# A change to a kernel

A Trainium2 kernel in raw Bass. Each change is traced through the code before it is run; then its result is given, and at the end why.

## The inputs

From the reference program:

~~~python
kernel_name = 'mk_seq_postln_d2_jaxref_r8_4e1522'
~~~

The reference program's inputs, by name, type and shape:

~~~text
L0_attn_x: float32 [8, 256, 128]
L0_attn_W_qkv: float32 [384, 128]
L0_attn_b_qkv: float32 [384]
L0_attn_W_out: float32 [128, 128]
L0_attn_b_out: float32 [128]
L0_ffn_gate_W: float32 [128, 8]
L0_ffn_gate_b: float32 [8]
L0_ffn_W1: float32 [8, 128, 256]
L0_ffn_b1: float32 [8, 256]
L0_ffn_W2: float32 [8, 256, 128]
L0_ffn_b2: float32 [8, 128]
L0_ffn_ln_gamma: float32 [128]
L0_ffn_ln_beta: float32 [128]
L1_attn_wg_w: float32 [128, 128]
L1_attn_wg_b: float32 [128]
L1_attn_wq_w: float32 [128, 128]
L1_attn_wq_b: float32 [128]
L1_attn_wk_w: float32 [128, 128]
L1_attn_wk_b: float32 [128]
L1_attn_wv_w: float32 [128, 128]
L1_attn_wv_b: float32 [128]
L1_attn_out_w: float32 [128, 128]
L1_attn_out_b: float32 [128]
L1_ffn_gate_w: float32 [128, 8]
L1_ffn_w1: float32 [8, 128, 256]
L1_ffn_b1: float32 [8, 256]
L1_ffn_w2: float32 [8, 256, 128]
L1_ffn_b2: float32 [8, 128]
L1_ffn_ln_g: float32 [8, 128]
L1_ffn_ln_b: float32 [8, 128]
~~~

## The kernel

This version passes the check below. Parts that the changes do not touch are left out, as marked.

~~~python
from contextlib import ExitStack
import concourse.bass as bass
from concourse import mybir
F32 = mybir.dt.float32
F32R = mybir.dt.float32r
U32 = mybir.dt.uint32
ALU = mybir.AluOpType
ACT = mybir.ActivationFunctionType
AX_X = mybir.AxisListType.X
P = 128
D = 128
HEADS = 16
DH = D // HEADS
EXPERTS = 8
HID = 256
# ... lines 16 to 19 left out
SEQS = 8
T = 256
TT = T // P
# ... lines 23 to 27 left out
INFO = 32
LN_EPS = 1e-5
LN_EPS_EXPERT = 1e-6
NINF = EXPERTS * HID + D
# ... lines 32 to 37 left out
def build(nc, xT, xtok, pack_a, pack_b, row_a, row_b, lnb, info, w1a, w2a, w1b, w2b, out):
    with ExitStack() as ctx:
# ... lines 40 to 48 left out
        for tile, names in ((packA, PACK_A), (packB, PACK_B), (rowA, ROW_A), (rowB, ROW_B)):
            at = 0
            for name, n in names:
                part[name] = tile[:, at:at + n]
                at += n
# ... lines 54 to 60 left out
        Lng = part["lng"].rearrange("p (e d) -> p e d", e=EXPERTS)
        Lnb = sb("Lnb", [EXPERTS, D])
        W1H = [sb(f"W1H{n}", [P, EXPERTS, HID], F32R) for n in range(2)]
# ... lines 64 to 66 left out
        infoW = sb("infoW", [INFO, NINF], F32R)
# ... lines 68 to 88 left out
        x1f = sb("x1f", [P, T])
# ... lines 90 to 101 left out
        rm = sb("rm", [INFO, 2, T], F32R)
# ... lines 103 to 105 left out
        x2f = sb("x2f", [P, T])
        x2H = sb("x2H", [P, T], F32R)
        x2L = sb("x2L", [P, T], F32R)
        eo = sb("eo", [P, 2, T])
# ... lines 110 to 129 left out
        mvC = sb("mvC", [P, TT, 2])
        rsC = sb("rsC", [P, TT])
# ... lines 132 to 147 left out
        V = sb("V", [P, TT, EXPERTS, D])
# ... lines 149 to 155 left out
        aD = sb("aD", [P, TT * EXPERTS])
        cD = sb("cD", [P, TT * EXPERTS])
# ... lines 158 to 162 left out
        rawW = V[:].rearrange("p t e d -> p (t e d)")
# ... lines 164 to 169 left out
        AoT, rdD, Ao, uq = x2f, den, ng, eo[:, 1]
        HIGH = [W1H[0][:], W2H[0][:], W1H[1][:], W2H[1][:]]
        LOW = [W1L[0][:], W2L[0][:], W1L[1][:], W2L[1][:]]
        for weights in (HIGH, LOW):
            for k in range(4):
                weights[k] = weights[k].rearrange("p a b -> p (a b)" if k % 2 == 0 else "p a b c -> p (a b c)")
        SA = [bank(f"SA{n}") for n in range(2)]
        SB = [bank(f"SB{n}") for n in range(2)]
        PA = bank("PA")
        Z = [bank(f"Z{n}") for n in range(2)]
        MI = bank("MI")
        stacks = nc.dram_tensor("stacks", [2, QD, PIECES, 32, T], F32)
        q_stack, k_stack = stacks[0], stacks[1]
# ... lines 183 to 189 stand in the diff
                ("q_shifted", 2), ("exp_psum", HEADS), ("exp_done", HEADS), ("pv_psum", G),
                ("o_copied", 2), ("o_psum", TT), ("o_inverse", TT), ("o_done", TT), ("oT_psum", 1),
                ("oT_done", 1), ("attn_psum", 1), ("attn_norm", 6), ("attn_power", 1), ("x1_done", TT),
                ("x1T_psum", 1), ("x1T_high", 2), ("x1T_low", 1), ("gate0_psum", 1), ("pick0", 13),
                ("gate0_exp", 1), ("value0", 3), ("route_psum", 1), ("route_done", 1),
                ("hid0_psum", 2 * EXPERTS), ("hid0_high", 2 * EXPERTS), ("hid0_low", 2 * EXPERTS - POOLED), ("hid0_low_pool", POOLED), ("hid0_relu", POOLED),
                ("out0_psum", 2 * EXPERTS), ("out0_copied", 2), ("boosted", 3), ("out0T_psum", 1),
                ("moe0_norm", 18), ("moe0_power", 2), ("xbet_done", 1), ("x2_done", TT),
                ("x2T_psum", 1), ("x2T_done", 1), ("q1_psum", 1), ("kvg_psum", TT), ("q1_min", 1),
                ("q1_exp", 2), ("q1_done", 1), ("kvg_done", TT), ("k1_min", 1), ("kg_exp", 2),
                ("k1_done", 1), ("kv_psum", 1), ("kv_blocks", 2), ("lin_psum", 1),
                ("lin_gated", 5), ("linT_psum", 1), ("linT_done", 1), ("xob_done", 1),
                ("linout_psum", 1), ("lin_norm", 6), ("lin_power", 1), ("x3_done", TT),
# ... lines 203 to 207 left out
                ("out1_copied", EXPERTS), ("out1T_psum", PAIRS), ("expert_sum", 2 * PAIRS), ("expert_norm", 23), ("expert_power", 1),
                ("expert_scaled", TT * EXPERTS), ("expert_gamma", TT), ("beta_psum", 1),
                ("expert_total", TT), ("last_norm", 7), ("last_power", 1), ("res_done", TT),
# ... lines 211 to 213 left out
        def count(name, b, step):
            value = b * per_sequence[name] + step
            return max(value, 0) if isinstance(value, int) else value
        def has(b):
            return not isinstance(b, int) or 0 <= b < SEQS
        def only(t, turn):
            return isinstance(t, int) and t == turn
# ... lines 221 to 238 left out
        def _(sp):
# ... lines 240 to 268 left out
            sp.wait_ge(sem["filled"], 1)
            sp.dma_start(q_stack[:, PIECES - 1].rearrange("i (a b) t -> i a (b t)", a=8),
                         Km[0:32, QD - 1].rearrange("p g t -> p (g t)").bitcast(F32)).then_inc(sem["stack_filled"], 16)
            sp.dma_start(k_stack[:, PIECES - 1].rearrange("i (a b) t -> i a (b t)", a=8),
                         Mx[0:32].rearrange("p g a b -> p (g a b)")).then_inc(sem["stack_filled"], 16)
            sp.wait_ge(sem["stack_filled"], 16 * 2)
            sp.wait_ge(sem["km_cleared"], 1)
# ... lines 276 to 288 left out
            with sp.Fori(2, SEQS - 2) as t:
# ... lines 290 to 292 left out
            for b in range(SEQS - 4, SEQS):
                store(b)
            sp.wait_ge(sem["stored"], 16 * SEQS)
        @block.gpsimd
        def _(pool):
            pool.memset(Mx[:].rearrange("p g a b -> p (g a b)"), 1.0).then_inc(sem["cleared"], 1)
            pool.wait_ge(sem["cleared"], 1)
            pool.memset(Km[:, QD - 1].rearrange("p g t -> p (g t)").bitcast(F32), 0.0).then_inc(sem["filled"], 1)
            pool.memset(Km[:, 0:QD - 1].rearrange("p i g t -> p (i g t)").bitcast(F32),
                        0.0).then_inc(sem["km_cleared"], 1)
            pool.memset(Vst[:].rearrange("p a b c -> p (a b c)"), 0.0).then_inc(sem["cleared"], 1)
            pool.memset(route[:].rearrange("p a b c -> p (a b c)"), 0.0).then_inc(sem["cleared"], 1)
            pool.wait_ge(sem["cleared"], 3)
            pool.memset(Vst[:, :, :, DH:DH + 1], 1.0).then_inc(sem["filled"], 1)
            pool.memset(route[:, :, :, 16:18], 1.0).then_inc(sem["filled"], 1)
            pool.memset(mhalf[:], -0.5).then_inc(sem["filled"], 1)
            pool.memset(KVG[:, :, 3 * D:3 * D + 2], 1.0).then_inc(sem["filled"], 1)
            pool.wait_ge(sem["stack_filled"], 16 * 2)
            pool.memset(Mx[:].rearrange("p g a b -> p (g a b)"), 0.0).then_inc(sem["filled"], 1)
            def split_low(k):
                pool.wait_ge(sem["raw_high"], k + 1)
                pool.tensor_tensor(LOW[k], rawW, HIGH[k].bitcast(F32), ALU.subtract).then_inc(sem["raw_split"], 1)
            def gelu_low(b, e):
                pool.wait_ge(sem["hid1_high"], count("hid1_high", b, e + 1))
                pool.tensor_tensor(hL[:, e % HRING], gf[:, e % GRING], hH[:, e % HRING].bitcast(F32),
                                   ALU.subtract).then_inc(sem["hid1_low_pool"], 1)
            def relu_low(b, n):
                k = n // 2
                pool.wait_ge(sem["hid0_high"], count("hid0_high", b, n + 1))
                pool.tensor_tensor(hL[:, n % HRING], gf[:, k % GRING], hH[:, n % HRING].bitcast(F32),
# ... lines 323 to 328 stand in the diff
                    split_low(0)
                    pool.wait_ge(sem["consts"], 16 * 2)
                if has(a):
                    pool.wait_ge(sem["x_in"], count("x_in", a, 32))
                    pool.wait_ge(sem["x1_done"], count("x1_done", a - 1, TT))
                    pool.tensor_tensor(xb[:], xto[:], Bo[:, None, :].broadcast_to([P, TT, D]),
                                       ALU.add).then_inc(sem["xb_done"], 1)
                if only(t, -1):
                    split_low(1)
                    split_low(2)
                if has(l):
                    pool.wait_ge(sem["x2_done"], count("x2_done", l, TT))
                    pool.wait_ge(sem["x3_done"], count("x3_done", l - 1, TT))
                    pool.tensor_tensor(xob[:], x2[:], Bout[:, None, :].broadcast_to([P, TT, D]),
                                       ALU.add).then_inc(sem["xob_done"], 1)
                if has(m):
                    relu_low(m, 1)
                    pool.wait_ge(sem["x1_done"], count("x1_done", m, TT))
                    pool.wait_ge(sem["x2_done"], count("x2_done", m - 1, TT))
                    pool.tensor_tensor(xbet[:], x1[:], Bet0[:, None, :].broadcast_to([P, TT, D]),
                                       ALU.add).then_inc(sem["xbet_done"], 1)
                if has(z):
                    pool.wait_ge(sem["expert_norm"], count("expert_norm", z, 21))
                    power(rsD[:], vrD[:], "expert_power")
                if has(m):
                    relu_low(m, 3)
# ... lines 355 to 361 stand in the diff
                        pool.tensor_scalar(V[:, tt, e], V[:, tt, e], aD[:, n:n + 1], cD[:, n:n + 1],
                                           ALU.mult, ALU.add).then_inc(sem["expert_scaled"], 1)
                elif has(m):
                    relu_low(m, 5)
# ... lines 366 to 378 stand in the diff
                if has(m):
                    pool.wait_ge(sem["moe0_norm"], count("moe0_norm", m, 9))
                    pool.wait_ge(sem["moe0_norm"], count("moe0_norm", m - 1, 11))
                    power(rsB[:, 0], mvB[:, 0, :, 1], "moe0_power")
                if has(l):
                    gelu_low(l, 1)
                if has(a):
                    pool.wait_ge(sem["attn_norm"], count("attn_norm", a, 6))
                    pool.wait_ge(sem["x1_done"], count("x1_done", a - 1, TT))
                    power(rsA[:], mvA[:, :, 1], "attn_power")
                if has(m):
                    pool.wait_ge(sem["moe0_norm"], count("moe0_norm", m, 18))
                    pool.wait_ge(sem["x2_done"], count("x2_done", m - 1, TT))
                    power(rsB[:, 1], mvB[:, 1, :, 1], "moe0_power")
# ... lines 393 to 397 left out
            with pool.Fori(2, SEQS - 2) as t:
                turn(t)
            for t in range(SEQS - 2, SEQS + 2):
                turn(t)
        @block.scalar
        def _(act):
            def qk_high(b):
                act.wait_ge(sem["qk_psum"], count("qk_psum", b, 1))
                act.wait_ge(sem["stack_out"], count("stack_out", b - 1, 16 * 6))
                for a in range(2):
                    act.activation(qkH[:, a], MI[:, a * T:(a + 1) * T], ACT.Identity,
# ... lines 409 to 422 left out
            def relu_high(b, n):
                act.wait_ge(sem["hid0_psum"], count("hid0_psum", b, n + 1))
# ... lines 425 to 427 left out
                        act.wait_ge(sem["hid0_low_pool"], count("hid0_low_pool", b, k - GRING + 1))
                    else:
                        low, step = low1(EXPERTS - GRING + k)
                        act.wait_ge(sem[low], count(low, b - 2, step))
                    act.activation(gf[:, k % GRING], Z[n % 2][:], ACT.Relu).then_inc(sem["hid0_relu"], 1)
                    act.wait_ge(sem["hid0_relu"], count("hid0_relu", b, k + 1))
                if n >= HRING:
                    act.wait_ge(sem["out0_psum"], count("out0_psum", b, n - HRING + 1))
                else:
                    act.wait_ge(sem["out1_psum"], count("out1_psum", b - 2, EXPERTS - HRING + n + 1))
                if by_pool(n):
                    act.activation(hH[:, n % HRING], gf[:, k % GRING], ACT.Identity).then_inc(sem["hid0_high"], 1)
                else:
                    act.activation(hH[:, n % HRING], Z[n % 2][:], ACT.Relu).then_inc(sem["hid0_high"], 1)
            def out_copy(b, r):
                act.wait_ge(sem["out0_psum"], count("out0_psum", b, (r + 1) * EXPERTS))
                act.wait_ge(sem["out0T_psum"], count("out0T_psum", b - 1, 1))
                act.activation(eo[:, r], MI[:, 0:T], ACT.Identity).then_inc(sem["out0_copied"], 1)
            def gelu(b, e):
                act.wait_ge(sem["hid1_psum"], count("hid1_psum", b, e + 1))
                if e >= GRING:
                    low, step = low1(e - GRING)
                    act.wait_ge(sem[low], count(low, b, step))
                elif has(b + 1):
                    act.wait_ge(sem["hid0_low_pool"], count("hid0_low_pool", b + 1, POOLED))
                else:
                    low, step = low1(EXPERTS - GRING + e)
                    act.wait_ge(sem[low], count(low, b - 1, step))
                for hh in range(HH):
                    act.activation(gf[:, e % GRING, hh * T:(hh + 1) * T], Z[e % 2][:, hh * T:(hh + 1) * T],
                                   ACT.Gelu, bias=B1b[:, e, hh:hh + 1]).then_inc(sem["hid1_gelu"], 1)
            def gelu_high(b, e):
# ... lines 460 to 462 left out
                elif has(b + 1):
                    act.wait_ge(sem["out0_psum"], count("out0_psum", b + 1, 2 * EXPERTS - HRING + e + 1))
# ... lines 465 to 467 left out
            def out1_copy(b, e):
                act.wait_ge(sem["out1_psum"], count("out1_psum", b, e + 1))
                if e >= 4:
                    act.wait_ge(sem["out1T_psum"], count("out1T_psum", b, e // 2 - 1))
                elif has(b + 2):
                    act.wait_ge(sem["o_psum"], count("o_psum", b + 2, TT))
                else:
                    act.wait_ge(sem["out1T_psum"], count("out1T_psum", b - 1, PAIRS - 1 + e // 2))
                act.activation(oT1[:, e // 2 % 2, (e % 2) * T:(e % 2 + 1) * T], SA[e % 2][:, 0:T], ACT.Identity,
                               bias=B2t[:, e:e + 1]).then_inc(sem["out1_copied"], 1)
            def attn_out(b):
                act.wait_ge(sem["oT_psum"], count("oT_psum", b, 1))
                act.wait_ge(sem["attn_psum"], count("attn_psum", b - 1, 1))
# ... lines 481 to 487 stand in the diff
            def router0_route(b):
                act.wait_ge(sem["route_psum"], count("route_psum", b, 1))
                act.wait_ge(sem["out0_psum"], count("out0_psum", b - 1, 2 * EXPERTS))
                act.activation(both(rm[:]), PA[0:INFO, :], ACT.Identity).then_inc(sem["route_done"], 1)
            def router0_exp(b):
                act.wait_ge(sem["pick0"], count("pick0", b, 6))
                act.wait_ge(sem["value0"], count("value0", b - 1, 3))
                act.activation(both(e0[:]), both(dl0[:]), ACT.Exp).then_inc(sem["gate0_exp"], 1)
            def lin_copy(b):
                act.wait_ge(sem["x2T_psum"], count("x2T_psum", b, 1))
                act.wait_ge(sem["linout_psum"], count("linout_psum", b - 1, 1))
                act.activation(xcf[:], SB[0][:, 0:T], ACT.Identity).then_inc(sem["x2T_done"], 1)
            def lin_queries(b):
# ... lines 501 to 520 left out
            def weights(b):
                act.wait_ge(sem["weightsT_psum"], count("weightsT_psum", b, 1))
                act.wait_ge(sem["beta_psum"], count("beta_psum", b - 1, 1))
                act.activation(wET[:], MI[0:EXPERTS, 0:T], ACT.Identity).then_inc(sem["weightsT_done"], 1)
# ... lines 525 to 527 left out
            def turn(t):
# ... lines 529 to 531 left out
                for e in range(EXPERTS):
# ... lines 533 to 541 left out
                    if only(t, -1) and e == 0:
                        split_high(1)
                        split_high(2)
                    if only(t, 0) and e == 4:
# ... lines 546 to 548 left out
                if only(t, -1):
# ... lines 550 to 599 left out
            act.activation(infoW[:], infoRaw, ACT.Identity).then_inc(sem["info_high"], 1)
            split_high(0)
            act.wait_ge(sem["info_split"], 1)
            for t in range(-1, 2):
                turn(t)
            with act.Fori(2, SEQS - 2) as t:
                turn(t)
            for t in range(SEQS - 2, SEQS + 2):
                turn(t)
        @block.tensor
        def _(pe):
            def project(b):
# ... lines 612 to 616 left out
                for a in range(2):
                    last = pe.matmul(MI[:, a * T:(a + 1) * T], Wqk[:, a], xTs[:], start=True, stop=True)
                last.then_inc(sem["qk_psum"], 1)
            def project_values(b):
                pe.wait_ge(sem["qk_low"], count("qk_low", b, 2))
                for tt in range(TT):
                    last = pe.matmul(MI[:, tt * D:(tt + 1) * D], xTs[:, tt * P:(tt + 1) * P], Wv,
# ... lines 624 to 637 left out
            def negmax(b, j):
                pe.wait_ge(sem["negmax"], count("negmax", b, 3 * j + 3))
                pe.wait_ge(sem["max_done"], count("max_done", b, (11, HEADS)[j]))
                for g in (2 * j, 2 * j + 1):
                    for tt in range(TT):
                        at = (g % 2) * T + tt * P
                        last = pe.transpose(SA[j][:, at:at + P], Mx[:, g, tt], idn)
# ... lines 645 to 694 left out
            def router0_gate(b):
                pe.wait_ge(sem["x1T_high"], count("x1T_high", b, 2))
                pe.wait_ge(sem["x1T_low"], count("x1T_low", b, 1))
                for tt in range(TT):
                    last = pe.matmul(PA[:, tt * EXPERTS:(tt + 1) * EXPERTS], x1f[:, tt * P:(tt + 1) * P], G0w,
                                     start=True, stop=True)
                last.then_inc(sem["gate0_psum"], 1)
            def router0_route(b):
                pe.wait_ge(sem["pick0"], count("pick0", b, 13))
                for r in range(2):
                    for tt in range(TT):
                        at = r * T + tt * P
                        last = pe.transpose(PA[0:INFO, at:at + P], route[:, tt, r], idn)
                last.then_inc(sem["route_psum"], 1)
            def hidden0(b, n):
                r, e = divmod(n, EXPERTS)
                if n == 0:
                    pe.wait_ge(sem["x1T_high"], count("x1T_high", b, 2))
# ... lines 713 to 719 stand in the diff
                else:
                    pe.wait_ge(sem["hid1_gelu"], count("hid1_gelu", b - 2, 2 * (EXPERTS - 2 + n) + 2))
                high, rest = ((x1H, x1L), (x2H, x2L))[r]
                for hh in range(HH):
# ... lines 724 to 733 stand in the diff
                o = MI[:, 0:T]
                if n == 0:
                    pe.wait_ge(sem["last_norm"], count("last_norm", b - 2, 1))
                    if has(b + 1):
                        pe.wait_ge(sem["v_done"], count("v_done", b + 1, 2))
                if e == 0:
                    if r == 1:
                        pe.wait_ge(sem["out0_copied"], count("out0_copied", b, 1))
                    pe.matmul(o, infoW[:, EXPERTS * HID:NINF], rm[:, r], start=True, stop=False)
                low, step = low0(n)
                pe.wait_ge(sem[low], count(low, b, step))
                for hh in range(HH):
                    h_high = hH[:, n % HRING, hh * T:(hh + 1) * T]
                    h_low = hL[:, n % HRING, hh * T:(hh + 1) * T]
                    pe.matmul(o, W2H[0][:, e, hh], h_high, start=False, stop=False)
                    pe.matmul(o, W2H[0][:, e, hh], h_low, start=False, stop=False)
                    last = pe.matmul(o, W2L[0][:, e, hh], h_high, start=False,
                                     stop=(e == EXPERTS - 1 and hh == HH - 1))
                last.then_inc(sem["out0_psum"], 1)
            def moe0_turns(b):
                pe.wait_ge(sem["out0_copied"], count("out0_copied", b, 2))
                for r in range(2):
                    for tt in range(TT):
                        at = (r * TT + tt) * D
                        last = pe.transpose(MI[:, at:at + D], eo[:, r, tt * P:(tt + 1) * P], idn)
                last.then_inc(sem["out0T_psum"], 1)
# ... lines 760 to 802 left out
            def router1_in(b):
                pe.wait_ge(sem["x3_done"], count("x3_done", b, TT))
# ... lines 805 to 816 left out
            def weights(b):
# ... lines 818 to 822 left out
                else:
                    pe.wait_ge(sem["last_norm"], count("last_norm", b - 1, 1))
                for tt in range(TT):
                    last = pe.transpose(MI[0:EXPERTS, tt * P:(tt + 1) * P], wE[:, tt], idn)
                last.then_inc(sem["weightsT_psum"], 1)
            def hidden1(b, e):
                if only(b, 0) and e == 0:
# ... lines 830 to 840 left out
                for hh in range(HH):
                    z = Z[e % 2][:, hh * T:(hh + 1) * T]
                    w = slice(hh * P, (hh + 1) * P)
                    pe.matmul(z, W1H[1][:, e, w], x3H[:], start=True, stop=False)
                    pe.matmul(z, W1H[1][:, e, w], x3L[:], start=False, stop=False)
                    last = pe.matmul(z, W1L[1][:, e, w], x3H[:], start=False, stop=True)
                last.then_inc(sem["hid1_psum"], 1)
            def outs1(b, e):
# ... lines 849 to 855 left out
                for hh in range(HH):
                    h_high = hH[:, e % HRING, hh * T:(hh + 1) * T]
                    h_low = hL[:, e % HRING, hh * T:(hh + 1) * T]
                    pe.matmul(o, W2H[1][:, e, hh], h_high, start=(hh == 0), stop=False)
                    pe.matmul(o, W2H[1][:, e, hh], h_low, start=False, stop=False)
                    last = pe.matmul(o, W2L[1][:, e, hh], h_high, start=False, stop=(hh == HH - 1))
# ... lines 862 to 876 left out
            def beta_sums(b):
                pe.wait_ge(sem["weightsT_done"], count("weightsT_done", b, 1))
                for tt in range(TT):
                    last = pe.matmul(MI[:, T + tt * D:T + (tt + 1) * D], wET[:, tt * P:(tt + 1) * P], Lnb[:],
                                     start=True, stop=True)
                last.then_inc(sem["beta_psum"], 1)
            def turn(t):
# ... lines 884 to 903 left out
                if only(t, -1):
                    pe.wait_ge(sem["filled"], 6)
# ... lines 906 to 910 left out
                if only(t, -1):
# ... lines 912 to 977 left out
            pe.wait_ge(sem["info_split"], 1)
# ... lines 979 to 981 left out
            with pe.Fori(2, SEQS - 2) as t:
                turn(t)
            for t in range(SEQS - 2, SEQS + 2):
                turn(t)
        @block.vector
        def _(dve):
            def qk_low(b):
                dve.wait_ge(sem["qk_high"], count("qk_high", b, 2))
                dve.wait_ge(sem["stack_out"], count("stack_out", b - 1, 16 * 6))
                for a in range(2):
                    dve.scalar_tensor_tensor(out=qkL[:, a], in0=MI[:, a * T:(a + 1) * T],
                                             scalar=Bqk[:, a:a + 1], in1=qkH[:, a].bitcast(F32),
                                             op0=ALU.add, op1=ALU.subtract).then_inc(sem["qk_low"], 1)
            def values(b):
                dve.wait_ge(sem["v_psum"], count("v_psum", b, 1))
                dve.wait_ge(sem["pv_psum"], count("pv_psum", b - 1, G))
                for kt in range(TT):
                    dve.tensor_tensor(Vst[:, kt, :, 0:DH],
                                      MI[:, kt * D:(kt + 1) * D].rearrange("p (h d) -> p h d", h=HEADS),
                                      Bv.rearrange("p (h d) -> p h d", h=HEADS), ALU.add).then_inc(sem["v_done"], 1)
# ... lines 1002 to 1005 left out
            def negmax(b, j):
                g = slice(2 * j, 2 * j + 2)
                at = Mx[:, g].rearrange("p g q (i c) -> p g i q c", c=32)
                dve.wait_ge(sem["max_done"], count("max_done", b, 8 * j + 8))
                dve.wait_ge(sem["negmax_psum"], count("negmax_psum", b - 1, 2))
                dve.tensor_scalar(nmH[:, g].rearrange("p g i q -> p (g i q)"),
                                  mx[:, g].rearrange("p g i q -> p (g i q)"), -1.0, None,
                                  ALU.mult).then_inc(sem["negmax"], 1)
                dve.tensor_scalar(at[:, :, :, :, 24], mx[:, g], -1.0, None, ALU.mult).then_inc(sem["negmax"], 1)
                dve.wait_ge(sem["negmax"], count("negmax", b, 3 * j + 2))
                dve.tensor_tensor(at[:, :, :, :, 25], at[:, :, :, :, 24], nmH[:, g].bitcast(F32),
                                  ALU.subtract).then_inc(sem["negmax"], 1)
            def shift(b, j):
                dve.wait_ge(sem["negmax_psum"], count("negmax_psum", b, j + 1))
                q = Qs[:, 2 * j:2 * j + 2].rearrange("p g t -> p (g t)")
                dve.tensor_tensor(q, SA[j][:], q.bitcast(F32), ALU.add).then_inc(sem["q_shifted"], 1)
            def attn_divide(b):
                for tt in range(TT):
# ... lines 1024 to 1028 left out
                    dve.tensor_tensor(Ao[:, tt].rearrange("p (h d) -> p h d", h=HEADS), o[:, :, 0:DH],
                                      rec[:, tt][:, :, None].broadcast_to([P, HEADS, DH]), ALU.mult).then_inc(sem["o_done"], 1)
            def statistics(b, name, step, y, stat, mv, eps):
# ... lines 1032 to 1034 left out
                dve.sem_inc(sem["held"], 1)
# ... lines 1036 to 1038 left out
                dve.tensor_scalar(mv[:, :, 1], mv[:, :, 1], eps, None, ALU.add).then_inc(sem[name], 1)
            def normalize(target, y, mv, rs, name):
                for tt in range(TT):
                    dve.tensor_scalar(target[:, tt], y[:, tt], mv[:, tt, 0:1], rs[:, tt:tt + 1],
                                      ALU.subtract, ALU.mult).then_inc(sem[name], 1)
            def attn_stats(b):
                dve.wait_ge(sem["attn_psum"], count("attn_psum", b, 1))
                dve.wait_ge(sem["xb_done"], count("xb_done", b, 1))
                dve.tensor_tensor(both(yA[:]), PA[:, T:2 * T], both(xb[:]), ALU.add).then_inc(sem["attn_norm"], 1)
# ... lines 1048 to 1056 left out
                dve.wait_ge(sem["hid0_psum"], count("hid0_psum", b - 1, EXPERTS))
                dve.tensor_tensor(x1L[:], PA[:, 0:T], x1H[:].bitcast(F32), ALU.subtract).then_inc(sem["x1T_low"], 1)
            def pick_two(b, psum_name, bankt, bias, lg, top, ix, ixf, name):
# ... lines 1060 to 1062 left out
                else:
                    dve.tensor_tensor(lg[:], bankt[:, 0:TT * EXPERTS].rearrange("p (a e) -> p a e", a=TT),
                                      bias[:, None, :].broadcast_to([P, TT, EXPERTS]), ALU.add).then_inc(sem[name], 1)
                dve.wait_ge(sem[name], count(name, b, 1))
                dve.sem_inc(sem["held"], 1)
# ... lines 1068 to 1070 left out
                dve.sem_inc(sem["held"], 1)
                for tt in range(TT):
                    dve.max_index(ix[:, tt], top[:, tt], lg[:, tt]).then_inc(sem[name], 1)
            def router0_pick(b):
# ... lines 1075 to 1088 left out
                dve.tensor_scalar(route[:, :, :, EXPERTS:2 * EXPERTS], chosen, -1.0, None, ALU.add).then_inc(sem["pick0"], 1)
                dve.tensor_copy(route[:, :, :, INFO - EXPERTS:INFO], chosen).then_inc(sem["pick0"], 1)
            def router0_values(b):
                dve.wait_ge(sem["gate0_exp"], count("gate0_exp", b, 1))
                dve.tensor_reduce(s0[:], e0[:], AX_X, ALU.add).then_inc(sem["value0"], 1)
                dve.wait_ge(sem["value0"], count("value0", b, 1))
                dve.reciprocal(r0[:], s0[:]).then_inc(sem["value0"], 1)
                dve.wait_ge(sem["value0"], count("value0", b, 2))
                dve.tensor_tensor(val0[:], e0[:, :, 0:2], r0[:][:, :, None].broadcast_to([P, TT, 2]),
                                  ALU.mult).then_inc(sem["value0"], 1)
            def relu_low(b, n):
                dve.wait_ge(sem["hid0_high"], count("hid0_high", b, n + 1))
                if n >= HRING:
                    dve.wait_ge(sem["out0_psum"], count("out0_psum", b, n - HRING + 1))
                else:
                    dve.wait_ge(sem["out1_psum"], count("out1_psum", b - 2, EXPERTS - HRING + n + 1))
                dve.scalar_tensor_tensor(out=hL[:, n % HRING], in0=Z[n % 2][:], scalar=0.0,
# ... lines 1106 to 1117 stand in the diff
                dve.wait_ge(sem["out0T_psum"], count("out0T_psum", b, 1))
                dve.wait_ge(sem["value0"], count("value0", b, 3))
                for tt in range(TT):
                    dve.scalar_tensor_tensor(out=f0[:, tt], in0=MI[:, tt * D:(tt + 1) * D],
                                             scalar=val0[:, tt, 0:1], in1=x1[:, tt], op0=ALU.mult,
                                             op1=ALU.add).then_inc(sem["moe0_norm"], 1)
                dve.wait_ge(sem["moe0_norm"], count("moe0_norm", b, 2))
                for tt in range(TT):
                    dve.scalar_tensor_tensor(out=f1[:, tt], in0=MI[:, (TT + tt) * D:(TT + tt + 1) * D],
                                             scalar=val0[:, tt, 1:2], in1=f0[:, tt], op0=ALU.mult,
                                             op1=ALU.add).then_inc(sem["moe0_norm"], 1)
                dve.wait_ge(sem["moe0_norm"], count("moe0_norm", b, 4))
                statistics(b, "moe0_norm", 4, f1, statB[:, 0], mvB[:, 0], LN_EPS)
            def moe0_norm(b):
# ... lines 1132 to 1136 left out
                dve.tensor_tensor(ng[:], n0[:], Gam0[:, None, :].broadcast_to([P, TT, D]), ALU.mult).then_inc(sem["moe0_norm"], 1)
                dve.wait_ge(sem["moe0_norm"], count("moe0_norm", b, 12))
                dve.wait_ge(sem["xbet_done"], count("xbet_done", b, 1))
                dve.tensor_tensor(yB[:], ng[:], xbet[:], ALU.add).then_inc(sem["moe0_norm"], 1)
# ... lines 1141 to 1148 left out
            def lin_features(b):
                dve.wait_ge(sem["q1_psum"], count("q1_psum", b, 1))
                dve.wait_ge(sem["q1_exp"], count("q1_exp", b - 1, 1))
                dve.tensor_scalar(uq, SB[0][:, T:2 * T], Bq1, 0.0, ALU.add, ALU.min).then_inc(sem["q1_min"], 1)
                for tt in range(TT):
# ... lines 1154 to 1157 left out
                    dve.tensor_tensor(KVG[:, tt, 0:3 * D], (SB[1], PA)[tt][:, 0:3 * D], Bkvg, ALU.add).then_inc(sem["kvg_done"], 1)
                dve.wait_ge(sem["kvg_done"], count("kvg_done", b, TT))
                dve.tensor_scalar(uk[:], KVG[:, :, D:2 * D], 0.0, None, ALU.min).then_inc(sem["k1_min"], 1)
            def lin_keys(b):
                dve.wait_ge(sem["q1_exp"], count("q1_exp", b, 2))
                dve.wait_ge(sem["lin_psum"], count("lin_psum", b - 1, 1))
                dve.tensor_tensor(qf[:], pq[:], eq[:], ALU.add).then_inc(sem["q1_done"], 1)
                dve.wait_ge(sem["kg_exp"], count("kg_exp", b, 1))
                dve.scalar_tensor_tensor(out=kf[:], in0=KVG[:, :, D:2 * D], scalar=0.0, in1=ek[:],
                                         op0=ALU.max, op1=ALU.add).then_inc(sem["k1_done"], 1)
            def lin_blocks(b):
                dve.wait_ge(sem["kv_psum"], count("kv_psum", b, 1))
                dve.wait_ge(sem["lin_psum"], count("lin_psum", b - 1, 1))
                dve.tensor_tensor(BD[:, 0:D], PA[:, 0:D], bmask, ALU.mult).then_inc(sem["kv_blocks"], 1)
                dve.tensor_scalar(BD[:, D:D + HEADS], bmask[:, ::DH], PA[:, D:D + 1], None,
                                  ALU.mult).then_inc(sem["kv_blocks"], 1)
            def lin_gate(b):
                read = PA[:].rearrange("p (a c) -> p a c", a=TT)
                dve.wait_ge(sem["lin_psum"], count("lin_psum", b, 1))
                dve.tensor_scalar(den1[:], read[:, :, D:D + HEADS], 1e-6, 2.0, ALU.add, ALU.mult).then_inc(sem["lin_gated"], 1)
                dve.wait_ge(sem["kg_exp"], count("kg_exp", b, 2))
                dve.wait_ge(sem["linT_psum"], count("linT_psum", b - 1, 1))
                dve.scalar_tensor_tensor(out=gnum[:], in0=tg[:], scalar=1.0, in1=read[:, :, 0:D],
                                         op0=ALU.add, op1=ALU.mult).then_inc(sem["lin_gated"], 1)
# ... lines 1182 to 1184 left out
                for tt in range(TT):
                    dve.tensor_tensor(go[:, tt].rearrange("p (h d) -> p h d", h=HEADS),
                                      gnum[:, tt].rearrange("p (h d) -> p h d", h=HEADS),
                                      den1[:, tt][:, :, None].broadcast_to([P, HEADS, DH]),
                                      ALU.mult).then_inc(sem["lin_gated"], 1)
            def lin_norm(b):
                dve.wait_ge(sem["linout_psum"], count("linout_psum", b, 1))
                dve.wait_ge(sem["xob_done"], count("xob_done", b, 1))
                dve.tensor_tensor(both(yC[:]), SA[0][:, T:2 * T], both(xob[:]), ALU.add).then_inc(sem["lin_norm"], 1)
                dve.wait_ge(sem["lin_norm"], count("lin_norm", b, 1))
                statistics(b, "lin_norm", 1, yC, statC, mvC, LN_EPS)
            def lin_norm_end(b):
                dve.wait_ge(sem["lin_power"], count("lin_power", b, 1))
                dve.wait_ge(sem["x3T_psum"], count("x3T_psum", b - 1, 1))
                normalize(x3, yC, mvC, rsC, "x3_done")
# ... lines 1200 to 1208 left out
            def router1_weights(b):
                dve.wait_ge(sem["pick1_exp"], count("pick1_exp", b, 1))
                dve.tensor_scalar(s1[:], e1[:], 1.0, None, ALU.add).then_inc(sem["weight1"], 1)
# ... lines 1212 to 1214 left out
                dve.tensor_tensor(w1[:, :, 1:2], e1[:], w1[:, :, 0:1], ALU.mult).then_inc(sem["weight1"], 1)
                dve.wait_ge(sem["weight1"], count("weight1", b, 3))
                dve.wait_ge(sem["pick1"], count("pick1", b, 7))
                for r in range(2):
                    for tt in range(TT):
                        dve.tensor_scalar(ohw[:, r, tt], iota, ixf1[:, tt, r:r + 1], w1[:, tt, r:r + 1],
                                          ALU.is_equal, ALU.mult).then_inc(sem["weight1"], 1)
                dve.wait_ge(sem["weight1"], count("weight1", b, 7))
                dve.wait_ge(sem["weightsT_psum"], count("weightsT_psum", b - 1, 1))
                dve.tensor_tensor(wE[:], ohw[:, 0], ohw[:, 1], ALU.add).then_inc(sem["weights_done"], 1)
# ... lines 1225 to 1228 left out
            def expert_sums(b, k):
                dve.wait_ge(sem["out1T_psum"], count("out1T_psum", b, k + 1))
                if only(b, 0):
                    dve.wait_ge(sem["raw_split"], 4)
                for tt in range(TT):
                    dve.tensor_tensor(V[:, tt, 2 * k:2 * k + 2],
                                      SB[k % 2][:, tt * T:(tt + 1) * T].rearrange("p (e d) -> p e d", e=2),
                                      x3[:, tt][:, None, :].broadcast_to([P, 2, D]),
                                      ALU.add).then_inc(sem["expert_sum"], 1)
            def expert_stats(b, k):
                dve.wait_ge(sem["expert_sum"], count("expert_sum", b, 2 * (k // 2 + 1)))
                for tt in range(TT):
                    dve.bn_stats(statD[:, tt * EXPERTS + k], V[:, tt, k]).then_inc(sem["expert_norm"], 1)
            def expert_scales(b):
                dve.wait_ge(sem["expert_norm"], count("expert_norm", b, 16))
                me, mo, ve, vo = (statD[:, :, k] for k in (1, 4, 2, 5))
                dve.tensor_tensor(smD[:], me, mo, ALU.add).then_inc(sem["expert_norm"], 1)
                dve.tensor_tensor(dfD[:], me, mo, ALU.subtract).then_inc(sem["expert_norm"], 1)
                dve.scalar_tensor_tensor(out=qdD[:], in0=ve, scalar=D * LN_EPS_EXPERT, in1=vo, op0=ALU.add,
                                         op1=ALU.add).then_inc(sem["expert_norm"], 1)
                dve.wait_ge(sem["expert_norm"], count("expert_norm", b, 19))
                dve.scalar_tensor_tensor(out=ddD[:], in0=dfD[:], scalar=0.25, in1=dfD[:], op0=ALU.mult,
                                         op1=ALU.mult).then_inc(sem["expert_norm"], 1)
                dve.wait_ge(sem["expert_norm"], count("expert_norm", b, 20))
                dve.scalar_tensor_tensor(out=vrD[:], in0=qdD[:], scalar=1.0 / D, in1=ddD[:], op0=ALU.mult,
                                         op1=ALU.add).then_inc(sem["expert_norm"], 1)
            def expert_scales_end(b):
                dve.wait_ge(sem["expert_power"], count("expert_power", b, 1))
                dve.wait_ge(sem["weights_done"], count("weights_done", b, 1))
                dve.tensor_tensor(aD[:], rsD[:], both(wE[:]), ALU.mult).then_inc(sem["expert_norm"], 1)
# ... lines 1259 to 1267 stand in the diff
                dve.tensor_tensor(both(zD[:]), MI[:, T:2 * T], both(x3[:]), ALU.add).then_inc(sem["last_norm"], 1)
            def last_stats_end(b):
                dve.wait_ge(sem["last_norm"], count("last_norm", b, 1))
                dve.wait_ge(sem["expert_total"], count("expert_total", b, TT))
                dve.tensor_tensor(both(yD[:]), both(zD[:]), both(rdD[:]), ALU.add).then_inc(sem["last_norm"], 1)
                dve.wait_ge(sem["last_norm"], count("last_norm", b, 2))
                statistics(b, "last_norm", 2, yD, statE, mvE, LN_EPS)
            def last_norm(b):
                dve.wait_ge(sem["last_power"], count("last_power", b, 1))
                normalize(res, yD, mvE, rsE, "res_done")
            def turn(t):
                z, l, m, a, n = t - 2, t - 1, t, t + 1, t + 2
                for e in range(EXPERTS):
# ... lines 1281 to 1286 left out
                        router0_values(m)
                    if has(l):
                        if e == 3:
                            lin_features(l)
                        if e == 5:
                            lin_keys(l)
                        if e == 7:
                            lin_blocks(l)
                    if has(z):
                        if e < 2:
                            expert_stats(z, 4 + 2 * e)
                            expert_stats(z, 5 + 2 * e)
                        if e == 1:
# ... lines 1300 to 1305 stand in the diff
                        negmax(a, 0)
                if has(m):
                    boost(m)
                if has(a):
                    shift(a, 0)
                if only(t, -1):
                    qk_low(n)
                for e in range(EXPERTS):
                    if has(a) and e < 4:
                        maximum(a, 12 + e)
                        if e == 3:
                            negmax(a, 1)
                    if has(m):
                        relu_low(m, EXPERTS + e)
                    if has(a) and e == 3:
                        shift(a, 1)
                    if has(l):
                        if e == 1:
                            lin_gate(l)
                        if e == 3:
                            lin_norm(l)
                        if e == 4:
# ... lines 1328 to 1334 stand in the diff
                        if e == 6:
                            last_norm(z)
                if has(l):
                    router1_pick(l)
                if has(a):
                    attn_divide(a)
                if has(m):
# ... lines 1342 to 1347 stand in the diff
                    moe0_norm(m)
                if has(a):
                    attn_norm(a)
                if has(m):
                    moe0_norm_stats(m)
                if has(l):
                    gelu_low(l, 2)
                if has(a):
                    x1_low(a)
                if has(m):
                    moe0_end(m)
                if has(l):
                    router1_weights(l)
# ... lines 1361 to 1382 left out
            dve.wait_ge(sem["filled"], 2)
# ... lines 1384 to 1386 left out
            dve.wait_ge(sem["info_high"], 1)
            dve.scalar_tensor_tensor(out=infoW[:], in0=infoW[:].bitcast(F32), scalar=lowr, in1=infoRaw,
                                     op0=ALU.mult, op1=ALU.add).then_inc(sem["info_split"], 1)
            for t in range(-1, 2):
                turn(t)
            with dve.Fori(2, SEQS - 2) as t:
                turn(t)
            for t in range(SEQS - 2, SEQS + 2):
                turn(t)
def kernel(**inputs):
# ... lines 1397 to 1403 left out
    def side_by_side(names, blocks):
        packed = np.zeros((P, sum(n for _, n in names)), np.float32)
        at = 0
        for name, n in names:
            packed[:blocks[name].shape[0], at:at + n] = blocks[name]
            at += n
# ... lines 1410 to 1444 left out
    sent = {
        "xT": x.transpose(0, 2, 1), "xtok": x.reshape(SEQS, TT, P, D).transpose(0, 2, 1, 3),
# ... lines 1447 to 1460 left out
    args.append(nc.dram_tensor("out_0", (SEQS, P, TT, D), F32, kind="ExternalOutput").ap())
# ... lines 1462 to 1464 left out
    return got.transpose(0, 2, 1, 3).reshape(SEQS, T, D)
~~~

## The check

Each version is built for the chip and then run in the instruction-level simulator with its race detector on. The run must end, and the outputs must be finite and agree with the reference within bounds. A version can fail by a data race, a semaphore race, a deadlock, NaN or inf, wrong values, a read of memory that it has not written, or a refusal by the build. The simulator fills memory that was never written with NaN and refuses most reads of bytes that still belong to an earlier tile.

## Change 1, to the kernel above

~~~diff
--- before.py
+++ after.py
@@ -183,7 +183,7 @@
         sem, per_sequence = {}, {}
         for name, per in (
                 ("near_consts", 0), ("consts", 0), ("info_in", 0), ("raw_in", 0), ("raw_high", 0), ("raw_split", 0),
-                ("cleared", 0), ("held", 0), ("km_cleared", 0), ("filled", 0), ("stack_filled", 0), ("info_high", 0), ("info_split", 0),
+                ("cleared", 0), ("held", 0), ("own_scaled", 0), ("own_gamma", 0), ("km_cleared", 0), ("filled", 0), ("stack_filled", 0), ("info_high", 0), ("info_split", 0),
                 ("x_in", 32), ("qk_psum", 1), ("v_psum", 1), ("qk_high", 2), ("qk_low", 2), ("v_done", 2),
                 ("stack_out", 16 * 6), ("stack_in", 16 * (1 + QD)), ("xb_done", 1),
                 ("max_psum", HEADS), ("max_done", HEADS), ("negmax", 6), ("negmax_psum", 2),
@@ -323,6 +323,10 @@
                                    ALU.subtract).then_inc(sem["hid0_low_pool"], 1)
             def power(target, variance, name):
                 pool.tensor_tensor(target, variance, mhalf[:, 0:variance.shape[1]], ALU.pow).then_inc(sem[name], 1)
+            def lin_power(b):
+                pool.wait_ge(sem["lin_norm"], count("lin_norm", b, 6))
+                pool.wait_ge(sem["x3_done"], count("x3_done", b - 1, TT))
+                power(rsC[:], mvC[:, :, 1], "lin_power")
             def turn(t):
                 z, l, m, a = t - 2, t - 1, t, t + 1
                 if only(t, -1):
@@ -355,7 +359,7 @@
                 if has(z):
                     pool.wait_ge(sem["expert_norm"], count("expert_norm", z, 23))
                     pool.sem_inc(sem["held"], 1)
-                    for n in range(TT * EXPERTS):
+                    for n in range(EXPERTS * only(t, SEQS + 1), TT * EXPERTS):
                         tt, e = divmod(n, EXPERTS)
                         if n == 6 and has(m):
                             relu_low(m, 5)
@@ -366,13 +370,14 @@
                 if only(t, 0):
                     split_low(3)
                 if has(z):
-                    for tt in range(TT):
-                        pool.wait_ge(sem["expert_scaled"], count("expert_scaled", z, (tt + 1) * EXPERTS))
+                    for tt in range(only(t, SEQS + 1), TT):
+                        if tt == 1 and has(l) and not has(m):
+                            lin_power(l)
+                        scaled = (tt + 1 - only(t, SEQS + 1)) * EXPERTS
+                        pool.wait_ge(sem["expert_scaled"], count("expert_scaled", z, scaled))
                         pool.tensor_tensor(V[:, tt], V[:, tt], Lng, ALU.mult).then_inc(sem["expert_gamma"], 1)
-                if has(l):
-                    pool.wait_ge(sem["lin_norm"], count("lin_norm", l, 6))
-                    pool.wait_ge(sem["x3_done"], count("x3_done", l - 1, TT))
-                    power(rsC[:], mvC[:, :, 1], "lin_power")
+                if has(l) and has(m):
+                    lin_power(l)
                 if has(z):
                     pool.wait_ge(sem["last_norm"], count("last_norm", z, 7))
                     power(rsE[:], mvE[:, :, 1], "last_power")
@@ -481,7 +486,7 @@
                 act.activation(AoT[:], PA[:, 0:T], ACT.Identity).then_inc(sem["oT_done"], 1)
             def router0_in(b):
                 act.wait_ge(sem["x1T_psum"], count("x1T_psum", b, 1))
-                act.wait_ge(sem["boosted"], count("boosted", b - 1, 1))
+                act.wait_ge(sem["boosted"], count("boosted", b - 1, 3))
                 act.wait_ge(sem["hid0_psum"], count("hid0_psum", b - 1, EXPERTS))
                 act.activation(x1f[:], PA[:, 0:T], ACT.Identity).then_inc(sem["x1T_high"], 1)
                 act.activation(x1H[:], PA[:, 0:T], ACT.Identity).then_inc(sem["x1T_high"], 1)
@@ -713,7 +718,7 @@
                     pe.wait_ge(sem["x1T_low"], count("x1T_low", b, 1))
                     pe.wait_ge(sem["route_done"], count("route_done", b, 1))
                 if n == EXPERTS:
-                    pe.wait_ge(sem["boosted"], count("boosted", b, 3))
+                    pe.wait_ge(sem["boosted"], count("boosted", b, 1))
                 if n >= 2:
                     low, step = low0(n - 2)
                     pe.wait_ge(sem[low], count(low, b, step))
@@ -724,10 +729,12 @@
                     z = Z[n % 2][:, hh * T:(hh + 1) * T]
                     w = slice(hh * P, (hh + 1) * P)
                     pe.matmul(z, W1H[0][:, e, w], high[:], start=True, stop=False)
-                    pe.matmul(z, W1H[0][:, e, w], rest[:], start=False, stop=False)
                     pe.matmul(z, W1L[0][:, e, w], high[:], start=False, stop=False)
                     at = e * HID + hh * P
-                    last = pe.matmul(z, infoW[:, at:at + P], rm[:, r], start=False, stop=True)
+                    pe.matmul(z, infoW[:, at:at + P], rm[:, r], start=False, stop=False)
+                    if n == EXPERTS and hh == 0:
+                        pe.wait_ge(sem["boosted"], count("boosted", b, 3))
+                    last = pe.matmul(z, W1H[0][:, e, w], rest[:], start=False, stop=True)
                 last.then_inc(sem["hid0_psum"], 1)
             def outs0(b, n):
                 r, e = divmod(n, EXPERTS)
@@ -1106,12 +1113,11 @@
                                          in1=hH[:, n % HRING].bitcast(F32), op0=ALU.max,
                                          op1=ALU.subtract).then_inc(sem["hid0_low"], 1)
             def boost(b):
-                dve.wait_ge(sem["out0_copied"], count("out0_copied", b, 1))
-                dve.scalar_tensor_tensor(out=x2f[:], in0=eo[:, 0], scalar=0.5, in1=x1f[:], op0=ALU.mult,
-                                         op1=ALU.add).then_inc(sem["boosted"], 1)
-                dve.wait_ge(sem["boosted"], count("boosted", b, 1))
+                dve.wait_ge(sem["out0_psum"], count("out0_psum", b, EXPERTS))
                 dve.wait_ge(sem["hid0_psum"], count("hid0_psum", b - 1, 2 * EXPERTS))
-                dve.tensor_copy(x2H[:], x2f[:]).then_inc(sem["boosted"], 1)
+                for target in (x2H, x2f):
+                    dve.scalar_tensor_tensor(out=target[:], in0=MI[:, 0:T], scalar=0.5, in1=x1f[:], op0=ALU.mult,
+                                             op1=ALU.add).then_inc(sem["boosted"], 1)
                 dve.wait_ge(sem["boosted"], count("boosted", b, 2))
                 dve.tensor_tensor(x2L[:], x2f[:], x2H[:].bitcast(F32), ALU.subtract).then_inc(sem["boosted"], 1)
             def moe0_stats(b):
@@ -1259,9 +1265,18 @@
                 dve.wait_ge(sem["expert_norm"], count("expert_norm", b, 22))
                 dve.scalar_tensor_tensor(out=cD[:], in0=smD[:], scalar=-0.5, in1=aD[:], op0=ALU.mult,
                                          op1=ALU.mult).then_inc(sem["expert_norm"], 1)
+            def own_tile(b):
+                for e in range(EXPERTS):
+                    dve.tensor_scalar(V[:, 0, e], V[:, 0, e], aD[:, e:e + 1], cD[:, e:e + 1], ALU.mult,
+                                      ALU.add).then_inc(sem["own_scaled"], 1)
+                dve.wait_ge(sem["own_scaled"], EXPERTS)
+                dve.tensor_tensor(V[:, 0], V[:, 0], Lng, ALU.mult).then_inc(sem["own_gamma"], 1)
             def expert_totals(b):
                 for tt in range(TT):
-                    dve.wait_ge(sem["expert_gamma"], count("expert_gamma", b, tt + 1))
+                    if only(b, SEQS - 1) and tt == 0:
+                        dve.wait_ge(sem["own_gamma"], 1)
+                    else:
+                        dve.wait_ge(sem["expert_gamma"], count("expert_gamma", b, tt + 1 - only(b, SEQS - 1)))
                     dve.tensor_reduce(rdD[:, tt], V[:, tt].rearrange("p e d -> p d e"), AX_X, ALU.add).then_inc(sem["expert_total"], 1)
             def last_stats(b):
                 dve.wait_ge(sem["beta_psum"], count("beta_psum", b, 1))
@@ -1300,6 +1315,9 @@
                             expert_scales(z)
                         if e == 3:
                             expert_scales_end(z)
+                            if only(t, SEQS + 1):
+                                dve.wait_ge(sem["expert_norm"], count("expert_norm", z, 23))
+                                own_tile(z)
                     if has(a) and e == 6:
                         if only(t, -1):
                             dve.wait_ge(sem["filled"], 6)
@@ -1328,7 +1346,7 @@
                             lin_norm_end(l)
                         if e == 7:
                             router1_low(l)
-                    if has(z):
+                    if has(z) and not only(t, SEQS):
                         if e == 5:
                             expert_totals(z)
                             last_stats_end(z)
@@ -1342,6 +1360,10 @@
                     moe0_stats(m)
                 if has(l):
                     gelu_low(l, 0)
+                if only(t, SEQS):
+                    expert_totals(z)
+                    last_stats_end(z)
+                    last_norm(z)
                 if has(a):
                     attn_stats(a)
                 if has(m):
~~~

### Trace

1. The diff, hunk by hunk.
 - Two new semaphores, `own_scaled` and `own_gamma`, 0 per sequence.
 - Pool: `lin_power(b)` becomes a helper with the same two waits.
 - Pool scaling loop starts at `EXPERTS * only(t, SEQS + 1)`.
 - Pool gamma loop starts at `only(t, SEQS + 1)`; the `expert_scaled` wait value is shifted; `lin_power(l)` sits between the two gammas when `has(l) and not has(m)`.
 - ACT `router0_in`: `boosted` step 1 becomes 3 (buffer x1f).
 - PE `hidden0`: entry wait at n=8 drops to `boosted` 1; the `rest` matmul moves last, behind a wait for 3.
 - DVE `boost`: reads bank MI instead of eo, writes x2H then x2f.
 - DVE: new `own_tile` on V[:,0]; `expert_totals` waits on it for sequence 7.
 - DVE: turn 8 moves `expert_totals`, `last_stats_end`, `last_norm` after `gelu_low(l, 0)`.

2. Does `boost` read finished data? It waits `out0_psum` ≥ 16b+8. PE's eighth `outs0` increments that after the matmul with `stop=True` at e=7. MI[:,0:T] then holds the value that ACT copies to eo. in0 is the only PSUM input and in1 is SBUF x1f, so the limit of one PSUM tensor input is kept. x1f comes from `router0_in` on ACT; PE's n=0 waits `x1T_high` 2 before the hidden matmuls, so `out0_psum` carries that order to DVE. Closed.

3. Can PE overwrite MI while `boost` reads it? `outs0(b,8)` issues `pe.matmul(o, infoW..., start=True)` after only `out0_copied` 1. The copy does not cover DVE's read. But `hidden0(b,8)` must precede `outs0(b,8)`, whose low operand derives from it, and hh=0 holds `pe.wait_ge(sem["boosted"], count("boosted", b, 3))`. At 3b+3 both MI reads are complete. That line closes it.

4. Are the `boosted` steps right? Increments: 3b+1 for x2H, 3b+2 for x2f, 3b+3 for x2L. PE enters n=8 at 3b+1 and issues W1H·x2H, W1L·x2H and infoW·rm, none of which touches x2L. The fourth matmul reads `rest` = x2L after 3b+3. For hh=1 the wait has already passed on PE's in-order queue. `start=True` stays on the first matmul and `stop=True` on the fourth, so the accumulation group is intact. For n=0..7, x1L is covered by the unchanged `x1T_low` wait at the top. DVE waits 3b+2 before the subtract reads x2f and x2H. Sound.

5. What about buffers overwritten by `boost`? x2H and x2L of b-1 are read by PE until `hid0_psum` 16b; that wait now precedes both writes. x2f is also AoT: the previous AoT reader is PE's attention matmul, whose `attn_psum` DVE awaited in `attn_stats`. The next writer, `attn_out(b+1)`, follows `oT_psum`, which follows DVE's `attn_divide`, later on DVE than `boost`. x1f now has two readers, both done by 3b+2, and `router0_in(b+1)` asks for 3b+3. F32R output from `scalar_tensor_tensor` is the form `relu_low` has.

6. Do ACT and DVE meet in bank MI? `out_copy(b,0)` waits `out0_psum` 16b+8 and reads MI[:,0:T]; `boost` waits the same value and reads the same columns. Nothing orders the two reads. The Trainium skill's PSUM page says two engines on one bank and quadrant collide, reads against reads included. As data, read against read needs no order: neither changes the bank and PE is held by step 3 and by `out0_copied`. Whether the simulator's check counts two reads as a conflict is not shown by the code. This stays open as the main risk.

7. The last turn, t=9, z=7. Pool's loop runs n=8..15, so V[:,1] only, and posts 8 `expert_scaled`: 7·16+8 = 120. The gamma loop has tt=1 only, `scaled` = (2−1)·8 = 8, wait 120: met. It posts `expert_gamma` 15. DVE `expert_totals(7)`: tt=0 waits `own_gamma` 1, tt=1 waits 14 + (2−1) = 15: met. For earlier turns `only` is False, the ranges start at 0 and the values are unchanged; inside Fori, t is not an int, so `only` is again False.

8. Does `own_tile` have its inputs? It waits `expert_norm` for step 23, which is cD's write; aD is step 22. V[:,0] came from DVE's `expert_sums`, awaited by `expert_stats`. The eight scalings post `own_scaled` 8 and the in-place multiply waits for 8. DVE has not been seen to wait for Lng, but Pool waited `consts` 32 before any gamma and DVE waited on `expert_gamma` in earlier turns, so the load is ordered. Pool touches only V[:,1] then; aD and cD are merely read by both. Lng and V[:,0] are both [128, 8, 128].

9. Turn 8: z=6, l=7, m=8 absent. Is there a cycle? Pool: gamma tt=0, `lin_power(7)`, gamma tt=1, then `last_power` after `last_norm` step 7, then `gelu_low(7,1)`. DVE: `lin_norm(7)`, `lin_norm_end(7)` (needs `lin_power`, now earlier), `router1_low`, `router1_pick`, `gelu_low(7,0)`, then `expert_totals(6)`. The last needs both gammas, which need only scalings and `lin_norm`. `gelu_low(7,0)` needs the first `hid1_high`, which comes before expert 1 on ACT, and beside `hid1_psum` `gelu(7,0)` waits only for sequence 6's lows since b+1 is absent. So Pool's delayed `gelu_low(7,1)` does not feed it. No cycle. The `lin_power` condition `has(l) and has(m)` fires at t=1..7, the other at t=8: once per sequence.

10. Does the delay in turn 8 endanger V or zD? `expert_sums(7)` must follow `router1_in`'s work, and its calls lie in left-out lines, with `expert_stats` for experts 4 onward in the next turn's first loop. No printed line between old and new positions writes V, rdD or zD. Aliases in left-out lines cannot be judged. `last_norm(6)` moves later, so it loses no wait.

11. Forecast: counts, group flags and ordering hold. The riskiest new access is DVE's read of MI in `boost`; against PE it is closed by the `boosted` 3 wait in `hidden0`. What remains is two concurrent reads by ACT and DVE, a possible bank conflict only if reads count. A pass is more likely.

Verdict before the run: it passes the check (chance of passing: 72 in 100).

### Result

The version failed with a data race.

~~~text
PsumBankConflict: PSUM bank conflict (core 0): DVE READ(MI) and the earlier Activation READ(MI) both use PSUM bank 7, partitions 0-31, and nothing orders them: the earlier instruction is Activation instruction #48 and engine DVE is only synchronized with Activation instructions through #47.
Prior Instruction I-754 : ACT Activation wait:S[out0T_psum]>=0 out=[dt.float32@eo_set:[[512, 128], [1, 256]]] in=[dt.float32@MI_set:[[512, 128], [1, 256]], 0, 1, 0] func=ActivationFunctionType.Identity  update:S[out0_copied]++1
Current Instruction I-5684 : DVE TensorScalarPtr wait:S[hid0_psum]>=0 out=[dt.float32r@x2H_set:[[256, 128], [1, 256]]] in=[dt.float32@MI_set:[[512, 128], [1, 256]], 0.5, dt.float32@x1f_set:[[256, 128], [1, 256]]] op0=AluOpType.mult reverse0=False op1=AluOpType.add reverse1=False apply_transpose=False is_tensor_scalar_addr=False is_scalar_tensor_tensor=True is_tensor_tensor_scan=False negate_second_output=False  update:S[boosted]++1
~~~

## Trying a fix

Step 6 left this open: I-754 is `out_copy`, Activation #48, and I-5684 is the first MI read in `boost`. DVE is synchronized only through #47. Waiting for `out0_copied` 1 supplies the missing order between both engines' bank 7 reads, while `boost` still reads MI directly.

~~~diff
--- before.py
+++ after.py
@@ -1115,4 +1115,5 @@
             def boost(b):
                 dve.wait_ge(sem["out0_psum"], count("out0_psum", b, EXPERTS))
+                dve.wait_ge(sem["out0_copied"], count("out0_copied", b, 1))
                 dve.wait_ge(sem["hid0_psum"], count("hid0_psum", b - 1, 2 * EXPERTS))
                 for target in (x2H, x2f):
~~~

The added wait puts both reads in `boost` after `out_copy(b, 0)`. The original `boost` held the same wait at the same place, so it adds no cycle there. `out_copy(b, 1)` needs PE work behind `boosted` 3, so it cannot overlap these reads. The remaining risk is a second fault hidden by this one, chiefly in `own_tile` or the reordered turn 8; their printed counts and order appear sound. Chance of passing: 86 in 100.

The patched version passed the check.

The run confirms that waiting for `out0_copied` removes the conflict in the simulator; the patched version was not run on a chip. The patch cures the fault by ordering the two reads. `boost` still reads MI directly, but gives up its start before ACT's first copy. The retained `out0_psum` wait is redundant, since `out_copy(b, 0)` already waits for that count. The order could instead be placed in `out_copy`, behind both reads in `boost`.

## Why change 1 failed

The deciding rule is in the Trainium skill's PSUM page: two engines on one bank and quadrant collide, reads against reads included. Before the change `boost` read `eo[:, 0]` from SBUF after `out0_copied`, so it made no MI read that could meet ACT's copy. On a chip, overlapping reads raise an error status and mostly return wrong data to the readers.

The trace in hindsight. Step 6 found the exact pair and then talked it down: "As data, read against read needs no order". It had just cited the rule that reads against reads collide. The equal waits in `out_copy` and `boost`, both 16b+8, already showed that nothing ordered the two. Step 11 then forecast a pass although the open risk met a stated chip rule, and its claim that "ordering" holds is false, since step 6 had found two reads that nothing orders.

Step 3 is right that PE cannot overwrite MI, but protection from a writer says nothing about two readers. Step 2 checked that the data was finished, not which other engine reads the bank. Step 5 counts two readers of `x1f`, the two instructions of `boost`, and leaves out PE's `router0_gate`, which reads `x1f` as well; the unchanged `hid0_psum` wait in `router0_in` covers that one, so no fault follows.

The counts in steps 4 and 7 hold: `boosted` 3b+1 to 3b+3, `expert_scaled` 112+8 = 120, `expert_gamma` 15. The patched version passed, so the check found no second fault behind the first.

To carry over. When a change moves an engine's read from an SBUF copy to the PSUM bank itself, look for every access by another engine to the same bank and quadrant that nothing orders with that read; reads by two engines need an order too.
